# A change to a kernel

A Trainium2 kernel in Tile for eight cores. Each change is traced through the code before it is run; then its result is given, and at the end why.

## The inputs

From the reference program:

~~~python
kernel_name = 'mk_xattn_ffn_d1_seqx_r2_866993'
~~~

The reference program's inputs, by name, type and shape, before any split over the cores:

~~~text
x: bfloat16 [8, 512, 512]
ctx_1024: bfloat16 [8, 77, 512]
L0_xattn_Wq: bfloat16 [512, 512]
L0_xattn_bq: bfloat16 [512]
L0_xattn_Wk: bfloat16 [512, 512]
L0_xattn_bk: bfloat16 [512]
L0_xattn_Wv: bfloat16 [512, 512]
L0_xattn_bv: bfloat16 [512]
L0_ffn_W_qkv: bfloat16 [512, 1536]
L0_ffn_b_qkv: bfloat16 [1536]
L0_ffn_W_gate: bfloat16 [512, 8]
L0_ffn_b_gate: bfloat16 [8]
L0_ffn_W_experts: bfloat16 [8, 512, 512]
L0_ffn_b_experts: bfloat16 [8, 512]
~~~

## The kernel

This version passes the check below.

~~~python
import concourse.bass as bass
from concourse import mybir
from concourse.libnrt import (
    PhysicalAddress,
    get_dma_mask_from_physical,
    logical_to_physical_core_id,
)
from concourse.masks import make_identity
BF = mybir.dt.bfloat16
F32 = mybir.dt.float32
ACT = mybir.ActivationFunctionType
OP = mybir.AluOpType
AX = mybir.AxisListType
ENG = mybir.EngineType
GROUP = [list(range(8))]
CORES = ("core_a", "core_b", "hbm")
D, S, E, H, NE = 512, 512, 77, 16, 8
EPS = 1e-5
def input_shard_spec():
    return {"x": (CORES, None, None), "ctx_1024": (CORES, None, None), "L0_xattn_Wk": (CORES, None)}
BOUND = 60.0
def fallback(tc, nc, psum, wk, att, q2T, k2T, vaug, blk, ident, scale):
    qm = wk.tile([128, 128], BF, name="fqm", bufs=1)
    mx = wk.tile([128, 1], F32, name="fmx", bufs=1)
    pr = wk.tile([128, S], BF, name="fpr", bufs=1)
    pT = wk.tile([128, 4, 128], BF, name="fpT", bufs=1)
    ri = wk.tile([128, 1], F32, name="fri", bufs=1)
    with tc.For_i(0, 4, 1) as qt, tc.For_i(0, 4, 1) as g:
        for j in range(4):
            sc = psum.tile([128, S], F32, name="fsc", tag="sc")
            tp = psum.tile([128, 4, 128], BF, name="ftp", tag="po0")
            po = psum.tile([128, 33], F32, name="fpo", tag="po1")
            nc.vector.tensor_scalar(qm[:], q2T[:, bass.ds(g, 1), bass.ds(qt * 128, 128)].squeeze(1), blk[:, j : j + 1], None, OP.mult)
            nc.tensor.matmul(sc[:], qm[:], k2T[:, bass.ds(g, 1), :].squeeze(1), start=True, stop=True)
            nc.vector.tensor_reduce(mx[:], sc[:], axis=AX.X, op=OP.max)
            nc.vector.tensor_scalar(mx[:], mx[:], -scale, None, OP.mult)
            nc.scalar.activation(pr[:], sc[:], ACT.Exp, bias=mx[:], scale=scale)
            for kt in range(4):
                nc.tensor.transpose(tp[:, kt, :], pr[:, kt * 128 : (kt + 1) * 128], ident[:])
            nc.vector.tensor_copy(pT[:], tp[:])
            for kt in range(4):
                nc.tensor.matmul(
                    po[:], pT[:, kt, :], vaug[:, kt, bass.ds(g * 4 + j, 1), :].squeeze(1), start=(kt == 0), stop=(kt == 3)
                )
            nc.vector.reciprocal(ri[:], po[:, 32:33])
            nc.vector.tensor_scalar(
                att[:, bass.ds(qt, 1), bass.ds(g * 128 + j * 32, 32)].squeeze(1), po[:, 0:32], ri[:], None, OP.mult
            )
def kernel(tc, ins, outs):
    nc = tc.nc
    out = outs[0]
    x_d = ins["x"][0]
    ext_d = ins["ctx_1024"][0]
    def wt(ap):
        return ap.rearrange("(t p) f -> p t f", p=128)
    with (
        tc.sbuf_pool(name="const", bufs=1) as cst,
        tc.sbuf_pool(name="wts", bufs=1) as wp,
        tc.sbuf_pool(name="act", bufs=1) as ap_,
        tc.sbuf_pool(name="work", bufs=2) as wk,
        tc.sbuf_pool(name="es", bufs=3) as esp,
    ):
        x = ap_.tile([128, 4, D], BF, name="x")
        xr = wt(x_d)
        wq = wp.tile([128, 4, D], BF, name="wq")
        wks = wp.tile([64, D], BF, name="wks")
        ext = wp.tile([E, D], BF, name="ext")
        wv = wp.tile([128, 4, D], BF, name="wv")
        wqkv = wp.tile([128, 4, 3 * D], BF, name="wqkv")
        wg = wp.tile([128, 4, NE], BF, name="wg")
        we = wp.tile([128, NE, 4, D], BF, name="we")
        rows = wp.tile([12, 128], BF, name="rows")
        bvb = cst.tile([128, D], BF, name="bvb")
        bv2b = cst.tile([128, D], BF, name="bv2b")
        bgb = cst.tile([128, NE], BF, name="bgb")
        bex = cst.tile([NE, D], BF, name="bex")
        ident = cst.tile([128, 128], BF, name="ident")
        make_identity(nc, ident[:])
        nc.gpsimd.dma_start(out=rows[0:4, :], in_=ins["L0_xattn_bq"][:].rearrange("(a b) -> a b", b=128))
        wq_d = wt(ins["L0_xattn_Wq"][:, :])
        nc.sync.dma_start(out=wks[:], in_=ins["L0_xattn_Wk"][:, :])
        nc.scalar.dma_start(out=wq[:, 0, :], in_=wq_d[:, 0, :])
        for a in range(1, 4):
            nc.sync.dma_start(out=wq[:, a, :], in_=wq_d[:, a, :])
        for t in range(4):
            nc.sync.dma_start(out=x[:, t, :], in_=xr[:, t, :])
        nc.gpsimd.dma_start(out=rows[4:12, :], in_=ins["L0_ffn_b_qkv"][0 : 2 * D].rearrange("(a b) -> a b", b=128))
        nc.sync.dma_start(out=ext[:], in_=ext_d)
        nc.sync.dma_start(out=wv[:], in_=wt(ins["L0_xattn_Wv"][:, :]))
        zt = cst.tile([128, S], BF, name="zt")
        nc.vector.memset(zt[:], 0.0)
        negh = cst.tile([128, 4], F32, name="negh")
        nc.vector.memset(negh[:], -0.5)
        iota8 = cst.tile([128, NE], F32, name="iota8")
        nc.gpsimd.iota(iota8[:], pattern=[[1, NE]], base=0, channel_multiplier=0, allow_small_or_imprecise_dtypes=True)
        blk = cst.tile([128, 4], F32, name="blk")
        nc.gpsimd.memset(blk[:], 1.0)
        nc.gpsimd.affine_select(
            out=blk[:], in_=blk[:], pattern=[[-32, 4]], base=0, channel_multiplier=1, compare_op=OP.is_ge, fill=0.0
        )
        nc.gpsimd.affine_select(
            out=blk[:], in_=blk[:], pattern=[[32, 4]], base=31, channel_multiplier=-1, compare_op=OP.is_ge, fill=0.0
        )
        ones = cst.tile([128, 1], F32, name="ones")
        nc.gpsimd.memset(ones[:], 1.0)
        oneb = cst.tile([128, 1], BF, name="oneb")
        nc.gpsimd.memset(oneb[:], 1.0)
        mine = wp.tile([128, 5, 64], BF, name="mine")
        nc.gpsimd.memset(mine[:, 4, :], 0.0)
        every = wp.tile([128, 5, 8, 64], BF, name="every")
        vaug = ap_.tile([128, 4, H, 33], BF, name="vaug")
        nc.gpsimd.memset(vaug[:, :, :, 32:33], 1.0)
        dmy = cst.tile([128, 1], F32, name="dmy")
        xb = ap_.tile([128, 4, D], BF, name="xb", tag="xb")
        x1 = ap_.tile([128, 4, D], BF, name="x1")
        h = ap_.tile([128, 4, D], BF, name="h", tag="h")
        hT = ap_.tile([128, 4, S], BF, name="hT")
        h2 = ap_.tile([128, 4, D], BF, name="h2")
        h2T = ap_.tile([128, 4, S], BF, name="h2T")
        x1b = ap_.tile([128, 4, D], BF, name="x1b", tag="xb")
        att = ap_.tile([128, 4, D], BF, name="att", tag="vtok")
        q2T = ap_.tile([128, 4, S], BF, name="q2T", tag="qT")
        k2T = ap_.tile([128, 4, S], BF, name="k2T", tag="h")
        hs = ap_.tile([128, NE, 4, S], BF, name="hs", tag="hs")
        cb = ap_.tile([128, NE, S], BF, name="cb")
        cT = wk.tile([NE, 4, 128], BF, name="cT", bufs=1)
        flag = wk.tile([1, 1], mybir.dt.int32, name="flag", bufs=1)
        with tc.manual_schedule(engines={ENG.PE, ENG.Activation, ENG.DVE, ENG.Pool, ENG.SP}):
            with tc.psum_pool(name="psA", bufs=1) as psA:
                def tpt():
                    return psA.tile([128, 4, 128], BF, name="tp", tag="tp", bufs=2)
                def mmt():
                    return psA.tile([128, S], F32, name="mm", tag="mm", bufs=4)
                nc.scalar.activation(dmy[:], zt[:, 0:1], ACT.Exp)
                st = wk.tile([128, 4, 6], F32, name="st", bufs=1)
                mv = wk.tile([128, 4, 2], F32, name="mv", bufs=1)
                sd = wk.tile([128, 4], F32, name="sd", bufs=1)
                rs = wk.tile([128, 4], F32, name="rs", bufs=1)
                extT = wp.tile([128, 4, E], BF, name="extT")
                bT = cst.tile([128, 12], F32, name="bT")
                bqT = cst.tile([128, 4], BF, name="bqT")
                def bn(t):
                    nc.vector.bn_stats(st[:, t, :], x[:, t, :])
                def agg(t):
                    nc.vector.bn_aggr(mv[:, t, :], st[:, t, :])
                def rstd1(q):
                    nc.vector.tensor_scalar(sd[:, q], mv[:, q, 1], EPS, None, OP.add)
                    rstd(q)
                def rstd(q):
                    nc.gpsimd.tensor_tensor(rs[:, q], sd[:, q], negh[:, q], OP.pow)
                xs = wk.tile([128, 4], F32, name="xs", bufs=1)
                sq = wk.tile([128, 4], F32, name="sq", bufs=1)
                def sum3():
                    jk = wk.tile([128, D], BF, name="jk")
                    nc.scalar.activation(jk[:], x[:, 3, :], ACT.Copy, accum_out=xs[:, 3:4])
                def sq3():
                    jk = wk.tile([128, D], BF, name="jk")
                    nc.scalar.activation(
                        jk[:], x[:, 3, :], ACT.Square, bias=xs[:, 3:4], scale=-float(D), accum_out=sq[:, 3:4]
                    )
                def var3():
                    nc.vector.tensor_scalar(sd[:, 2:3], mv[:, 2, 1:2], EPS, None, OP.add)
                    nc.vector.tensor_scalar(mv[:, 3, 0:1], xs[:, 3:4], 1.0 / D, None, OP.mult)
                    nc.vector.tensor_scalar(sd[:, 3:4], sq[:, 3:4], 1.0 / D**3, EPS, OP.mult, OP.add)
                def norm(t):
                    nc.vector.tensor_scalar(
                        h[:, t, :], x[:, t, :], mv[:, t, 0:1], rs[:, t : t + 1], OP.subtract, OP.mult
                    )
                def warm(n, wu=None):
                    if wu is None:
                        wu = mmt()
                    for _ in range(n):
                        nc.tensor.matmul(wu[:], zt[:, :128], zt[:], start=True, stop=True)
                    return wu
                def transp(src, dstT, t, dve=False):
                    tp = tpt()
                    for c in range(4):
                        nc.tensor.transpose(tp[:, c, :], src[:, t, c * 128 : (c + 1) * 128], ident[:])
                    (nc.vector.tensor_copy if dve else nc.scalar.copy)(dstT[:, :, t * 128 : (t + 1) * 128], tp[:])
                warm(5)
                wqT = ap_.tile([128, 4, D], BF, name="wqT", tag="vtok")
                wkT = wp.tile([128, 4, 64], BF, name="wkT")
                vext = wk.tile([E, D], BF, name="vext", bufs=1)
                def wk_tr():
                    tp = tpt()
                    for hh in range(4):
                        nc.tensor.transpose(tp[:, hh, :64], wks[:, hh * 128 : (hh + 1) * 128], ident[:64, :64])
                    nc.scalar.copy(wkT[:], tp[:, :, :64])
                def wq_tr(a, dve=False):
                    tp = psA.tile([128, 4, 128], BF, name="tpm", tag="mm", bufs=4)
                    for hh in range(4):
                        nc.tensor.transpose(tp[:, hh, :], wq[:, a, hh * 128 : (hh + 1) * 128], ident[:])
                    (nc.vector.tensor_copy if dve else nc.scalar.copy)(wqT[:, :, a * 128 : (a + 1) * 128], tp[:])
                def v_tok(t, dve=False):
                    pv = mmt()
                    for a in range(4):
                        nc.tensor.matmul(
                            pv[:], hT[:, a, t * 128 : (t + 1) * 128], wv[:, a, :], start=(a == 0), stop=(a == 3)
                        )
                    (nc.vector.tensor_copy if dve else nc.scalar.copy)(vtok[:, t, :], pv[:])
                wk_tr()
                wq_tr(0)
                wq_tr(1, True)
                tpb = psA.tile([128, 12], BF, name="tpb", tag="ss", bufs=2)
                nc.tensor.transpose(tpb[:, 0:4], rows[0:4, :], ident[:4, :4])
                nc.vector.tensor_copy(bqT[:], tpb[:, 0:4])
                wq_tr(2)
                bn(0)
                agg(0)
                rstd1(slice(0, 1))
                wq_tr(3)
                pb_ = psA.tile([1, 64], F32, name="pb_", tag="ss", bufs=2)
                for hh in range(4):
                    nc.tensor.matmul(pb_[:], bqT[:, hh : hh + 1], wkT[:, hh, :], start=(hh == 0), stop=(hh == 3))
                nc.scalar.copy(mine[0:1, 4, :], pb_[:])
                pm_ = psA.tile([128, 4, 64], F32, name="pm_", tag="ss", bufs=2)
                for a in range(4):
                    for hh in range(4):
                        nc.tensor.matmul(
                            pm_[:, a, :], wqT[:, hh, a * 128 : (a + 1) * 128], wkT[:, hh, :],
                            start=(hh == 0), stop=(hh == 3),
                        )
                nc.scalar.copy(mine[:, 0:4, :], pm_[:])
                vtok = ap_.tile([128, 4, D], BF, name="vtok", tag="vtok")
                with tc.collective(replica_groups=GROUP, shared_outs=[every[:]], sems=1) as cc0:
                    cc0.remote_dma_broadcast_einops(every[:], mine[:], remote_sem=cc0.sems[0], repeat="R p a j -> S p a R j")
                    bn(1)
                    agg(1)
                    rstd1(slice(1, 2))
                    norm(0)
                    warm(3)
                    sum3()
                    transp(h, hT, 0)
                    bn(2)
                    sq3()
                    agg(2)
                    norm(1)
                    tp = tpt()
                    for a in range(4):
                        nc.tensor.transpose(tp[:, a, :E], ext[:, a * 128 : (a + 1) * 128], ident[:E, :E])
                    nc.scalar.copy(extT[:], tp[:, :, :E])
                    v_tok(0)
                    var3()
                    rstd(slice(2, 4))
                    transp(h, hT, 1, dve=True)
                    norm(2)
                    norm(3)
                    tpb2 = psA.tile([128, 12], BF, name="tpb2", tag="ss", bufs=2)
                    nc.tensor.transpose(tpb2[:], rows[:], ident[:12, :12])
                    nc.scalar.copy(bT[:], tpb2[:])
                    pe_ = mmt()
                    for a in range(4):
                        nc.tensor.matmul(pe_[:E, :], extT[:, a, :], wv[:, a, :], start=(a == 0), stop=(a == 3))
                    nc.scalar.copy(vext[:], pe_[:E, :])
                    cc0.wait_inc(cc0.sems[0], 16, acquire=[every[:]])
                pbt = psA.tile([128, 4], F32, name="pbt", tag="ss", bufs=2)
                for c in range(4):
                    nc.tensor.matmul(
                        pbt[:, c : c + 1], every[0:1, 4, 2 * c : 2 * c + 2, :].rearrange("p r j -> p (r j)"), oneb[0:1, :], start=True, stop=True
                    )
                bpT = wk.tile([128, 4], F32, name="bpT", bufs=1)
                nc.vector.tensor_copy(bpT[:], pbt[:])
                fence = nc.dram_tensor("fence", [128, 4], F32)
                nc.sync.dma_start(out=fence[:, :], in_=bpT[:])
                nc.sync.dma_start(out=bvb[:], in_=ins["L0_xattn_bv"][:].partition_broadcast(128))
                wqkv_d = wt(ins["L0_ffn_W_qkv"][:, :])
                for j in (2, 1, 0):
                    nc.sync.dma_start(out=wqkv[:, :, j * D : (j + 1) * D], in_=wqkv_d[:, :, j * D : (j + 1) * D])
                nc.sync.dma_start(out=wg[:], in_=wt(ins["L0_ffn_W_gate"][:, :]))
                nc.sync.dma_start(out=bgb[:], in_=ins["L0_ffn_b_gate"][:].partition_broadcast(128))
                nc.sync.dma_start(out=bv2b[:], in_=ins["L0_ffn_b_qkv"][2 * D : 3 * D].partition_broadcast(128))
                nc.sync.dma_start(out=bex[:], in_=ins["L0_ffn_b_experts"][:, :])
                for e in range(NE):
                    nc.sync.dma_start(out=we[:, e], in_=wt(ins["L0_ffn_W_experts"][e]))
                pT = ap_.tile([128, 4, S], BF, name="pT", tag="qT")
                prod = ap_.tile([128, 4, S], BF, name="prod", tag="hs")
                def p_mm(c, i):
                    q = slice(256 * i, 256 * i + 256)
                    pp = mmt()
                    for a in range(4):
                        nc.tensor.matmul(
                            pp[:, :256], every[:, a, 2 * c : 2 * c + 2, :].rearrange("p r j -> p (r j)"), hT[:, a, q],
                            start=(a == 0), stop=(a == 3),
                        )
                    if (c, i) == (3, 1):
                        nc.vector.tensor_scalar(pT[:, c, q], pp[:, :256], bpT[:, c : c + 1], None, OP.add)
                    else:
                        nc.scalar.activation(pT[:, c, q], pp[:, :256], ACT.Identity, bias=bpT[:, c : c + 1])
                    nc.vector.tensor_tensor(prod[:, c, q], pT[:, c, q], hT[:, c, q], OP.mult)
                nm = wk.tile([128, 4], F32, name="nm", bufs=1)
                ee = wk.tile([128, 4, E + 1], BF, name="ee", bufs=1)
                ssum = wk.tile([128, 4], F32, name="ssum", bufs=1)
                rr = wk.tile([128, 4], F32, name="rr", bufs=1)
                dg = wk.tile([128, 4, 128], BF, name="dg", bufs=1)
                eT = wk.tile([E, 4, 128], BF, name="eT", bufs=1)
                def s_mm(i):
                    ps = psA.tile([128, 2, E + 1], F32, name="ps_s", tag="ss", bufs=2)
                    for u in range(2):
                        q = slice((2 * i + u) * 128, (2 * i + u + 1) * 128)
                        for c in range(4):
                            nc.tensor.matmul(ps[:, u, :E], pT[:, c, q], extT[:, c, :], start=(c == 0), stop=(c == 3))
                    for u in range(2):
                        q = slice((2 * i + u) * 128, (2 * i + u + 1) * 128)
                        for c in range(4):
                            nc.tensor.matmul(
                                ps[:, u, E : E + 1], prod[:, c, q], oneb[:], start=(c == 0), stop=(c == 3)
                            )
                    nc.vector.tensor_reduce(nm[:, 2 * i : 2 * i + 2], ps[:], axis=AX.X, op=OP.max, negate=True)
                    return ps
                def exps(i, ps):
                    for u in range(2):
                        t = 2 * i + u
                        nc.scalar.activation(
                            ee[:, t, :], ps[:, u, :], ACT.Exp, bias=nm[:, t : t + 1], accum_out=ssum[:, t : t + 1]
                        )
                def e_tr(i, eng):
                    tp = tpt()
                    for t in (2 * i, 2 * i + 1):
                        nc.tensor.transpose(tp[:E, t % 2, :], ee[:, t, :E], ident[:])
                    nc.vector.tensor_copy(eT[:, 2 * i : 2 * i + 2, :], tp[:E, 0:2, :])
                    for t in (2 * i, 2 * i + 1):
                        eng.tensor_scalar(dg[:, t, :], ident[:], ee[:, t, E : E + 1], None, OP.mult)
                    nc.vector.reciprocal(rr[:, 2 * i : 2 * i + 2], ssum[:, 2 * i : 2 * i + 2])
                for t in range(4):
                    nc.gpsimd.tensor_tensor(xb[:, t, :], x[:, t, :], bvb[:], OP.add)
                p_mm(0, 0)
                transp(h, hT, 2)
                transp(h, hT, 3, dve=True)
                for c in range(1, 4):
                    p_mm(c, 0)
                p_mm(0, 1)
                p_mm(1, 1)
                ps0 = s_mm(0)
                p_mm(2, 1)
                exps(0, ps0)
                p_mm(3, 1)
                v_tok(1)
                e_tr(0, nc.vector)
                ps1 = s_mm(1)
                exps(1, ps1)
                lg = wk.tile([128, 4, NE], F32, name="lg", bufs=1)
                def x1_mm(t, px=None):
                    if px is None:
                        px = mmt()
                    nc.tensor.matmul(px[:], dg[:, t, :], vtok[:, t, :], start=True, stop=False)
                    nc.tensor.matmul(px[:], eT[:, t, :], vext[:], start=False, stop=True)
                    return px
                def x1_ev(t, px):
                    nc.vector.scalar_tensor_tensor(
                        x1[:, t, :], px[:], rr[:, t : t + 1], xb[:, t, :], OP.mult, OP.add,
                        accum_out=xs[:, t : t + 1],
                    )
                def x1_stat(t):
                    jk = wk.tile([128, D], BF, name="jk")
                    nc.scalar.activation(
                        jk[:], x1[:, t, :], ACT.Square, bias=xs[:, t : t + 1], scale=-float(D), accum_out=sq[:, t : t + 1]
                    )
                def x1_var(i):
                    q = slice(2 * i, 2 * i + 2)
                    nc.vector.tensor_scalar(sd[:, q], sq[:, q], 1.0 / D**3, EPS, OP.mult, OP.add)
                    rstd(q)
                    nc.vector.tensor_scalar(xs[:, q], xs[:, q], -1.0 / D, None, OP.mult)
                def x1_norm(t):
                    nc.vector.tensor_scalar(
                        h2[:, t, :], x1[:, t, :], xs[:, t : t + 1], rs[:, t : t + 1], OP.add, OP.mult
                    )
                def x1_bn(t):
                    nc.vector.bn_stats(st[:, t, :], x1[:, t, :])
                def x1_bn_norm(t):
                    nc.vector.tensor_scalar(
                        h2[:, t, :], x1[:, t, :], mv[:, t, 0:1], rs[:, t : t + 1], OP.subtract, OP.mult
                    )
                def gate_mm(i):
                    pg = psA.tile([128, 2, NE], F32, name="pg", tag="ss", bufs=2)
                    for t in (2 * i, 2 * i + 1):
                        for a in range(4):
                            nc.tensor.matmul(
                                pg[:, t % 2, :], h2T[:, a, t * 128 : (t + 1) * 128], wg[:, a, :],
                                start=(a == 0), stop=(a == 3),
                            )
                    return pg
                def gate_ev(i, pg):
                    nc.vector.tensor_tensor(
                        lg[:, 2 * i : 2 * i + 2, :], pg[:], bgb[:].unsqueeze(1).to_broadcast([128, 2, NE]), OP.add
                    )
                def v_ops(pool, t, eng):
                    cell = {}
                    def mm(a):
                        if a == 0:
                            cell["pv"] = pool.tile(
                                [128, D], F32, name="pv2", tag="mm" if pool is psA else "pm", bufs=4 if pool is psA else 2
                            )
                        nc.tensor.matmul(
                            cell["pv"][:], h2T[:, a, t * 128 : (t + 1) * 128], wqkv[:, a, 2 * D :],
                            start=(a == 0), stop=(a == 3),
                        )
                        if a == 3:
                            src = cell["pv"][:].rearrange("p (h d) -> p h d", d=32)
                            if eng is nc.scalar:
                                eng.copy(vaug[:, t, :, 0:32], src)
                            else:
                                eng.tensor_copy(vaug[:, t, :, 0:32], src)
                    return [(lambda a=a: mm(a)) for a in range(4)]
                mq = wk.tile([128, 2, 4], F32, name="mq", bufs=1)
                def qk_ops(pool, c, j, lo=0, hi=S):
                    cell = {}
                    def mm(a):
                        if a == 0:
                            cell["pq"] = pool.tile(
                                [128, S], F32, name="pq2", tag="mm" if pool is psA else "pm", bufs=4 if pool is psA else 2
                            )
                        pq = cell["pq"]
                        nc.tensor.matmul(
                            pq[:, lo:hi], wqkv[:, a, j * D + c * 128 : j * D + (c + 1) * 128], h2T[:, a, lo:hi],
                            start=(a == 0), stop=(a == 3),
                        )
                        if a == 3 and pool is not psA:
                            qk_ev(c, j, pq, lo, hi)
                    return cell, [(lambda a=a: mm(a)) for a in range(4)]
                def qk_ev_act(c, j, pq, lo, hi):
                    nc.scalar.activation(
                        (q2T, k2T)[j][:, c, lo:hi], pq[:, lo:hi], ACT.Identity, bias=bT[:, 4 + 4 * j + c : 5 + 4 * j + c]
                    )
                def qk_ev(c, j, pq, lo, hi):
                    nc.vector.tensor_scalar(
                        (q2T, k2T)[j][:, c, lo:hi], pq[:, lo:hi], bT[:, 4 + 4 * j + c : 5 + 4 * j + c], None, OP.add
                    )
                def qk_abs(c, j):
                    nc.vector.tensor_reduce(
                        mq[:, j, c : c + 1], (q2T, k2T)[j][:, c, :], axis=AX.X, op=OP.max, apply_absolute_value=True
                    )
                px = [x1_mm(0), x1_mm(1)]
                x1_ev(0, px[0])
                x1_stat(0)
                x1_ev(1, px[1])
                x1_stat(1)
                v_tok(2, dve=True)
                e_tr(1, nc.gpsimd)
                v_tok(3)
                px += [x1_mm(2), x1_mm(3)]
                x1_var(0)
                x1_norm(0)
                x1_norm(1)
                x1_ev(2, px[2])
                x1_ev(3, px[3])
                transp(h2, h2T, 0)
                x1_stat(2)
                x1_stat(3)
                transp(h2, h2T, 1, dve=True)
                x1_var(1)
                for f in v_ops(psA, 0, nc.vector):
                    f()
                for j in (1, 0):
                    cell, fs = qk_ops(psA, 0, j, 0, 256)
                    for f in fs:
                        f()
                    qk_ev_act(0, j, cell["pq"], 0, 256)
                x1_norm(2)
                x1_norm(3)
                vf = v_ops(psA, 1, nc.vector)
                for f in vf[:2]:
                    f()
                transp(h2, h2T, 2)
                transp(h2, h2T, 3, dve=True)
                vf[2]()
                vf[3]()
                cell, fs = qk_ops(psA, 0, 0, 256, 512)
                for f in fs:
                    f()
                qk_ev_act(0, 0, cell["pq"], 256, 512)
                pg0 = gate_mm(0)
                pg1 = gate_mm(1)
                gate_ev(0, pg0)
                gate_ev(1, pg1)
                for t in range(4):
                    nc.gpsimd.tensor_tensor(x1b[:, t, :], x1[:, t, :], bv2b[:], OP.add)
            m8 = wk.tile([128, 4, NE], F32, name="m8", bufs=1)
            i8 = wk.tile([128, 4, NE], mybir.dt.uint32, name="i8", bufs=1)
            i8f = wk.tile([128, 4, 2], F32, name="i8f", bufs=1)
            ge = wk.tile([128, 4, NE], F32, name="ge", bufs=1)
            gs = wk.tile([128, 4], F32, name="gs", bufs=1)
            k0 = wk.tile([128, 4, NE], F32, name="k0", bufs=1)
            k1 = wk.tile([128, 4, NE], F32, name="k1", bufs=1)
            comb = wk.tile([128, 4, NE], BF, name="comb", bufs=1)
            def gate_top():
                for t in range(4):
                    nc.vector.max(m8[:, t, :], lg[:, t, :])
                nc.vector.tensor_tensor(ge[:], lg[:], m8[:, :, 0:1].to_broadcast([128, 4, NE]), OP.subtract)
                for t in range(4):
                    nc.vector.max_index(i8[:, t, :], m8[:, t, :], lg[:, t, :])
                nc.vector.tensor_copy(i8f[:], i8[:, :, 0:2])
                iob = iota8[:].unsqueeze(1).to_broadcast([128, 4, NE])
                nc.vector.tensor_tensor(k0[:], iob, i8f[:, :, 0:1].to_broadcast([128, 4, NE]), OP.is_equal)
                nc.vector.tensor_tensor(k1[:], iob, i8f[:, :, 1:2].to_broadcast([128, 4, NE]), OP.is_equal)
                nc.vector.tensor_tensor(k0[:], k0[:], k1[:], OP.add)
            def gate_exp():
                nc.scalar.activation(ge[:], ge[:], ACT.Exp)
            def gate_comb():
                nc.vector.tensor_reduce(gs[:], ge[:], axis=AX.X, op=OP.add)
                nc.vector.reciprocal(gs[:], gs[:])
                nc.vector.tensor_tensor(k0[:], k0[:], ge[:], OP.mult)
                nc.vector.tensor_tensor(comb[:], k0[:], gs[:].unsqueeze(2).to_broadcast([128, 4, NE]), OP.mult)
            def gate_rest(pool):
                tp = pool.tile([128, 4, 128], BF, name="ctp", tag="pm", bufs=2)
                for t in range(4):
                    nc.tensor.transpose(tp[:NE, t, :], comb[:, t, :], ident[:])
                nc.vector.tensor_copy(cT[:], tp[:NE])
                cdram = nc.dram_tensor("cdram", [NE, S], BF)
                nc.sync.dma_start(out=cdram[:, :], in_=cT[:].rearrange("e t s -> e (t s)"))
                for lo, hi in ((0, 2), (2, NE)):
                    nc.sync.dma_start(
                        out=cb[:, lo:hi, :],
                        in_=cdram[lo:hi, :].rearrange("e s -> (e s)").partition_broadcast(128).rearrange(
                            "p (e s) -> p e s", s=S
                        ),
                    )
            def hs_ev(e):
                nc.vector.tensor_tensor(hs[:, e], h2T[:], cb[:, e, :].unsqueeze(1).to_broadcast([128, 4, S]), OP.mult)
            recv = [ap_.tile([128, 8, D], BF, name=f"recv{t}") for t in range(4)]
            stage = [ap_.tile([128, D], BF, name=f"stage{t}") for t in range(4)]
            scale = 1.0 / (32.0**0.5)
            with tc.psum_pool(name="psB", bufs=1, reuse_waits="tile") as psB:
                state = {"pm": {}}
                def moe_pm(t):
                    if t not in state["pm"]:
                        state["pm"][t] = psB.tile([128, D], F32, name="pm", tag="pm", bufs=2)
                    return state["pm"][t]
                def moe_ops(t, lo=0, hi=D):
                    def bias():
                        nc.tensor.matmul(moe_pm(t)[:, lo:hi], cT[:, t, :], bex[:, lo:hi], start=True, stop=False)
                    def mm(e, a):
                        nc.tensor.matmul(
                            moe_pm(t)[:, lo:hi], hs[:, e, a, t * 128 : (t + 1) * 128], we[:, e, a, lo:hi],
                            start=False, stop=(e == NE - 1 and a == 3),
                        )
                    return [bias] + [(lambda e=e, a=a: mm(e, a)) for e in range(NE) for a in range(4)]
                fill = qk_ops(psB, 0, 1, 256, 512)[1] + v_ops(psB, 2, nc.vector) + v_ops(psB, 3, nc.vector)
                for c in range(1, 4):
                    for j in (1, 0):
                        fill += qk_ops(psB, c, j)[1]
                def moe_ev(t):
                    nc.vector.tensor_tensor(stage[t][:], moe_pm(t)[:], x1b[:, t, :], OP.add)
                mark = []
                for t in range(2):
                    fill += moe_ops(t) + [lambda t=t: moe_ev(t)]
                    mark.append(len(fill))
                fill += moe_ops(2)
                done = [0]
                def filler(n):
                    for f in fill[done[0] : done[0] + n]:
                        f()
                    done[0] = min(len(fill), done[0] + n)
                def guard(pb_ap):
                    mp = wk.tile([128, 4], F32, name="mp", bufs=1)
                    mp4 = wk.tile([128, 4, 4], F32, name="mp4", bufs=1)
                    nc.vector.tensor_tensor(mp[:], mq[:, 0, :], mq[:, 1, :], OP.mult)
                    nc.vector.tensor_tensor(
                        mp4[:], mp[:].unsqueeze(2).to_broadcast([128, 4, 4]),
                        blk[:].unsqueeze(1).to_broadcast([128, 4, 4]), OP.mult,
                    )
                    pb = pb_ap
                    nc.tensor.matmul(
                        pb, ones[:], mp4[:].rearrange("p a b -> p (a b)"), start=False, stop=True, skip_group_check=True
                    )
                    fl = wk.tile([1, 1], F32, name="fl", bufs=1)
                    nc.vector.tensor_reduce(fl[:], pb, axis=AX.X, op=OP.max)
                    nc.vector.tensor_scalar(flag[:], fl[:], BOUND / scale, None, OP.is_le)
                po = None
                units = [(g, kt) for g in range(4) for kt in range(4)]
                pend = None
                HS = {3: (0,), 4: (1,), 5: (2,), 6: (3,), 7: (4,), 8: (5, 6), 9: (7,)}
                ABS = {10: 0, 11: 1, 12: 2, 13: 3}
                FILL = [8, 7, 6, 6, 6, 6] + [6] * 10
                def av(g, kt, es, po, j0, j1):
                    for j in range(j0, j1):
                        for qt in range(4):
                            nc.tensor.matmul(
                                po[qt // 2][:, qt % 2, j, :], es[:, j, qt * 128 : (qt + 1) * 128],
                                vaug[:, kt, 4 * g + j, :],
                                start=(kt == 0 and j == 0 and qt % 2 == 0), stop=(kt == 3), skip_group_check=True,
                            )
                def po_ev(g, po):
                    for i in range(2):
                        ri = wk.tile([128, 2, 4], F32, name="ri")
                        nc.vector.reciprocal(ri[:], po[i][:, :, :, 32])
                        nc.vector.tensor_tensor(
                            att[:, 2 * i : 2 * i + 2, g * 128 : (g + 1) * 128].rearrange("p u (j d) -> p u j d", d=32),
                            po[i][:, :, :, 0:32], ri[:].unsqueeze(3).to_broadcast([128, 2, 4, 32]), OP.mult,
                        )
                for r, (g, kt) in enumerate(units):
                    sc = psB.tile([128, 4, S], F32, name="sc", tag="sc")
                    es = esp.tile([128, 4, S], BF, name="es")
                    for j in range(4):
                        nc.tensor.matmul(
                            sc[:, j, :], k2T[32 * j : 32 * j + 32, g, kt * 128 : (kt + 1) * 128],
                            q2T[32 * j : 32 * j + 32, g, :], start=True, stop=True,
                        )
                    for u in range(2):
                        nc.scalar.activation(
                            es[:, 2 * u : 2 * u + 2, :], sc[:, 2 * u : 2 * u + 2, :], ACT.Exp, scale=scale
                        )
                        if r == 0 and u == 0:
                            gate_top()
                            gate_exp()
                            gate_comb()
                    if pend:
                        av(*pend, 2, 4)
                        if pend[1] == 3:
                            po_ev(pend[0], pend[3])
                    if kt == 0:
                        pot = [psB.tile([128, 280], F32, name=f"po{i}", tag=f"po{i}") for i in range(2)]
                        po = [p[:, :264].rearrange("p (u j d) -> p u j d", u=2, j=4) for p in pot]
                    filler(FILL[r])
                    if r == 0:
                        gate_rest(psB)
                    for e in HS.get(r, ()):
                        hs_ev(e)
                    if r in ABS:
                        qk_abs(ABS[r], 0)
                        qk_abs(ABS[r], 1)
                    if r == 14:
                        guard(pot[1][0:1, 264:280])
                    av(g, kt, es, po, 0, 2)
                    pend = (g, kt, es, po)
                av(*pend, 2, 4)
                po_ev(pend[0], pend[3])
                with tc.collective(replica_groups=GROUP, shared_outs=[r[:] for r in recv], sems=6) as cc:
                    def send(i, t, lo, hi):
                        if t < 2:
                            nc.vector.tensor_tensor(stage[t][:], stage[t][:], att[:, t, :], OP.add)
                        else:
                            nc.vector.tensor_tensor(stage[t][:, lo:hi], moe_pm(t)[:, lo:hi], x1b[:, t, lo:hi], OP.add)
                        rows_t = out[:, t * 128 : (t + 1) * 128, lo:hi].rearrange("r p d -> p r d")
                        for arm in tc.SwitchCoreId([ENG.Pool, ENG.SP], n=256):
                            me = arm.logical % 8
                            dst = logical_to_physical_core_id(arm.logical - me, arm.node_id_4, trn_type="TRN2")
                            if me:
                                pa = PhysicalAddress.from_phys(dst, node_id=arm.node_id_4)
                                cc.remote_dma(
                                    recv[t][:, me, lo:hi], stage[t][:, lo:hi], remote_sem=cc.sems[i], pid=pa.pnc,
                                    routing_id=pa.rid, dma_engine_mask=get_dma_mask_from_physical(arm.pa.phys, dst),
                                )
                            else:
                                cc.wait_entry_barrier(synchronizes=[recv[t][:, :, lo:hi]])
                                n = sum(
                                    get_dma_mask_from_physical(
                                        logical_to_physical_core_id(arm.logical + r, arm.node_id_4, trn_type="TRN2"), dst
                                    ).bit_count()
                                    for r in range(1, 8)
                                )
                                nc.sync.dma_start(out=rows_t[:, 0, :], in_=stage[t][:, lo:hi])
                                cc.wait_inc(cc.sems[i], n, acquire=[recv[t][:, :, lo:hi]])
                                nc.sync.dma_start(out=rows_t[:, 1:, :], in_=recv[t][:, 1:, lo:hi])
                    safe = nc.values_load(
                        flag[:], min_val=0, max_val=1,
                        skip_runtime_bounds_check_because="the flag is the result of a comparison",
                    )
                    with tc.If(safe < 1):
                        fallback(tc, nc, psB, wk, att, q2T, k2T, vaug, blk, ident, scale)
                    for t in (2, 3):
                        nc.gpsimd.tensor_tensor(x1b[:, t, :], att[:, t, :], x1b[:, t, :], OP.add)
                    for t in range(4):
                        if t < 2:
                            filler(max(0, mark[t] - done[0]))
                            send(t, t, 0, D)
                        elif t == 2:
                            filler(len(fill))
                            send(2, 2, 0, D)
                        else:
                            for k, (lo, hi) in enumerate(((0, 256), (256, 384), (384, 512))):
                                state["pm"].pop(3, None)
                                for f in moe_ops(3, lo, hi):
                                    f()
                                send(3 + k, 3, lo, hi)
~~~

## The check

Each version is built for the chip and then run in the instruction-level simulator with its race detector on. The run must end, and the outputs must be finite and agree with the reference within bounds. A version can fail by a data race, a semaphore race, a deadlock, NaN or inf, wrong values, a read of memory that it has not written, or a refusal by the build. The simulator fills memory that was never written with NaN and refuses most reads of bytes that still belong to an earlier tile. Tile gives a tile its slot at its first write; tiles of one tag take their slots in the order in which the code first writes them, while other ready work may be reordered; a deadlock over slots is found when the kernel is built.

## Change 1, to the kernel above

~~~diff
--- before.py
+++ after.py
@@ -568,9 +568,9 @@
                 po = None
                 units = [(g, kt) for g in range(4) for kt in range(4)]
                 pend = None
-                HS = {3: (0,), 4: (1,), 5: (2,), 6: (3,), 7: (4,), 8: (5, 6), 9: (7,)}
+                HS = {4: (1,), 5: (2,), 6: (3,), 7: (4, 5), 8: (6,), 9: (7,)}
                 ABS = {10: 0, 11: 1, 12: 2, 13: 3}
-                FILL = [8, 7, 6, 6, 6, 6] + [6] * 10
+                FILL = [8, 7, 7, 6, 6, 6] + [6] * 10
                 def av(g, kt, es, po, j0, j1):
                     for j in range(j0, j1):
                         for qt in range(4):
@@ -610,9 +610,11 @@
                     if kt == 0:
                         pot = [psB.tile([128, 280], F32, name=f"po{i}", tag=f"po{i}") for i in range(2)]
                         po = [p[:, :264].rearrange("p (u j d) -> p u j d", u=2, j=4) for p in pot]
+                    if r == 1:
+                        gate_rest(psB)
+                    if r == 3:
+                        hs_ev(0)
                     filler(FILL[r])
-                    if r == 0:
-                        gate_rest(psB)
                     for e in HS.get(r, ()):
                         hs_ev(e)
                     if r in ABS:
~~~

### Trace

1. The hunks, in order.
 - `HS` loses key 3. Expert 0 moves out of it, expert 5 moves from round 8 to round 7, and 8 holds only 6. This touches `hs`, `cb`, `h2T`.
 - `FILL[2]` goes from 6 to 7, so every later filler boundary shifts by one. This touches tag `pm` (2 bufs), `q2T`, `k2T`, `hs`, `we`.
 - `gate_rest(psB)` moves from after round 0's filler to before round 1's filler. This touches `ctp` (tag `pm`), `comb`, `cT`, `cdram`, `cb`.
 - `hs_ev(0)` now runs in round 3 before the filler.

2. Index table of `fill`. `qk_ops(psB, 0, 1, 256, 512)` is 0–3, v2 is 4–7, v3 is 8–11. The six tiles of c=1..3 are 12–35 (c1: 12–19, c2: 20–27, c3: 28–35). `moe_ops(0)` has its bias at 36, `mm(e,a)` at 37+4e+a (up to 68), and `moe_ev(0)` at 69, so mark[0]=70. `moe_ops(1)` is 70–102, its ev 103, mark[1]=104. `moe_ops(2)` is 104–136, so the length is 137.
 Old ends by round: 8, 15, 21, 27, 33, 39, 45, 51, 57, 63, 69, ... 99. New ends: 8, 15, 22, 28, 34, 40, 46, 52, 58, 64, 70, ... 100.

3. Does any expert matmul now precede its `hs_ev`? A matmul written before its producer would read unwritten `hs` bytes. By round, with fillers ahead of that round's `HS`:
 - r5 runs 34–39: bias and e0 a0–2. `hs_ev(0)` is in r3.
 - r6 runs 40–45: e0, e1 (41–44), e2 (45). `hs_ev(1)` is in r4, `hs_ev(2)` in r5.
 - r7 runs 46–51: e2 and e3 (49–51). `hs_ev(3)` is in r6.
 - r8 runs 52–57: e3, e4 (53–56), e5 (57). `hs_ev(4)` and `hs_ev(5)` are in r7.
 - r9 runs 58–63: e5, e6 (61–63). `hs_ev(6)` is in r8.
 - r10 runs 64–69: e6, e7 (65–68), then `moe_ev(0)`. `hs_ev(7)` is in r9.
 Index 57 would have been the trap: the old `8: (5, 6)` puts expert 5 after r8's filler. `7: (4, 5)` closes it. Experts 0–7 each appear once.

4. Does `gate_rest` still precede the readers of `cT` and `cb`? `comb` is written by `gate_comb()` in r0. `nc.vector.tensor_copy(cT[:], tp[:NE])` and both `cb` DMAs are written in r1. The first `cb` read is `hs_ev(0)` in r3, and the first `cT` read is index 36 in r5. Both are later in the code, and Tile tracks the tile dependencies. The SP queue has no other DMA between the two positions of `gate_rest`, so its order is unchanged.

5. Can `ctp` jam tag `pm`? At r1, done=8, which is a tile boundary: k2T's half and v2 are finished with evacuations written. The first-write order stays k2, v2, `ctp`, v3, the same sequence as when `gate_rest` followed r0's filler. `ctp` takes the slot of the first tile, whose `qk_ev` is earlier on DVE. No accumulation is open at that point. Banks remain 4 (`sc`) + 1 + 1 (`po`) + 2 (`pm`) = 8; `ctp` is 1 KiB per partition, one bank. The move also puts the transposes after `av(*pend, 2, 4)`, which uses `po` banks only.

6. Do the in-order queues form a cycle? On DVE, `hs_ev(0)` now stands before r3's evacuations and may wait for `cb`. `cb` comes from SP, which waits on the `cT` copy, which waits on r1's transposes, which wait on r0's `comb`. Every wait points back in the written order, so stalling costs time only.

7. Attention inputs. v2 and k2T's second half end in r0, before kt=2 in r2. v3 ends at index 11 in r1. Group 1 at r4 needs indices 12–19, ended by r2. Group 2 at r8 needs up to 27, and group 3 at r12 needs up to 35, ended in r5. `ABS` begins at r10 and `guard` at r14, later than all of these.

8. `hs` shares its slot with `prod`. The last `prod` reads are `s_mm(1)`, long before r3; the earlier first write within r3 changes nothing there.

9. Tail. done=100: `filler(max(0, 70-100))` does nothing, then 4 ops finish t=1 through `moe_ev(1)` before `send(1, ...)`, then 33 ops for t=2. The tiles of t=1, 2 and 3 cycle through two slots, with each predecessor's reader written first. The semaphores of `cc` are untouched.

10. No fault was found. The riskiest new access is index 57 reading `hs[:, 5]` in r8, closed by `7: (4, 5)`; next is `hs_ev(0)` reading `cb`, closed by `if r == 1: gate_rest(psB)`. The forecast is a pass.

Verdict before the run: it passes the check (chance of passing: 96 in 100).

### Result

The version passed the check.

## Why change 1 passed

A near version read memory that it had not written, or went out of bounds:

~~~text
concourse.bass_interp.WorkerFailure: Worker process crashed during simulation: 1 (exit code 1), 2 (exit code 1), 3 (exit code 1), 4 (exit code 1), 5 (exit code 1), 6 (exit code 1), 7 (exit code 1), 8 (exit code 1)
Worker 1 raised RuntimeError: Attempt to read data for sbuf tensor hs_170 (id: 40) accessed memory that's uninitialized
(The other workers' errors are in this exception's `raised`, and on stderr.)
~~~

From that version to this one:

~~~diff
--- before.py
+++ after.py
@@ -569,5 +569,5 @@
                 units = [(g, kt) for g in range(4) for kt in range(4)]
                 pend = None
-                HS = {4: (1,), 5: (2,), 6: (3,), 7: (4,), 8: (5, 6), 9: (7,)}
+                HS = {4: (1,), 5: (2,), 6: (3,), 7: (4, 5), 8: (6,), 9: (7,)}
                 ABS = {10: 0, 11: 1, 12: 2, 13: 3}
                 FILL = [8, 7, 7, 6, 6, 6] + [6] * 10
~~~

The easiest break is the written order of one expert matmul and its multiply. `FILL[2]` rises from 6 to 7, so round 8's filler runs indices 52–57 instead of 51–56. Index 57 is 37 + 4·5 + 0, the first matmul of expert 5, which reads `hs[:, e, a, ...]` with e = 5. In the loop, `filler(FILL[r])` stands before `for e in HS.get(r, ()):`, so that expert's `hs_ev`, if placed through `HS`, must sit in an earlier round. `7: (4, 5)` puts it one round before.

The near version kept `8: (5, 6)` with the same `FILL`. There `hs_ev(5)` followed index 57 in round 8, and the message reports an uninitialized read of `hs_170`. The message names the tensor only; the slice is expert 5's, since the two versions differ only in the round of `hs_ev(5)` and that move ends the fault.

All other experts keep their order: 0 is multiplied in round 3 and first read at index 37 in round 5; 7 is multiplied in round 9 and first read at 65 in round 10. The deciding rule, write before read in written order, comes from the code and the stated check.

On a chip. No chip run of this version is shown, and a pass in the simulator leaves that open.

The trace in hindsight. The forecast was right. Step 3 decided it: the recounted boundaries 8, 15, 22, 28, 34, 40, 46, 52, 58, 64, 70 hold, and index 57 is where the near version failed. Step 4 is false in "the first `cT` read is index 36 in r5": the first read is `nc.sync.dma_start(out=cdram[:, :], ...)` inside `gate_rest`, in round 1. That read follows the copy into `cT`, so its conclusion stands. Step 5's "No accumulation is open at that point" holds for tag `pm` but not for `po`: the `po` sums of group 0 stay open from kt 0 to kt 3, in other banks. The pass settles, for the simulator, the slot question of step 5 and the queue question of step 6. Step 9's 4 and 33 remaining operations recount correctly.

To carry over. When a filler quota grows in a software-pipelined loop whose producers are keyed by round, recompute each round's index range and check that every producer is written before the first consumer index, especially where the range's last index newly reaches the next expert.
